# A change to a kernel

A Trainium2 kernel in raw Bass for eight cores. Each change is traced through the code before it is run; then its result is given, and at the end why.

## The inputs

From the reference program:

~~~python
kernel_name = 'mk_conv_preact_d2_conv_nchw512_ab1c07'
_drawn_inputs = setup_inputs
def setup_inputs(seed: int = 0):
    np.random.seed(seed)
    _w = jnp.asarray
    def _rec_inputs():
        import jax
        import jax.numpy as jnp
        _gk = jax.random.key(seed)
        x = -0.0002928 + 1 * jax.random.normal(jax.random.fold_in(_gk, 1), (8, 512, 32, 32), jnp.float32)
        return x
    x = _rec_inputs()
    def _L0_conv_setup():
        import jax, jax.numpy as jnp
        import numpy as np
        DIM = 512
        NUM_HEADS = 8
        KEY_DIM = 64
        VALUE_DIM = 64
        key = jax.random.key(seed)
        k1, k2, k3, k4, k5 = jax.random.split(key, 5)
        s = DIM ** (-0.5)
        x = jax.random.normal(k1, (8, DIM, 32, 32), dtype=jnp.float32)
        query_proj = jax.random.normal(k2, (NUM_HEADS, KEY_DIM, DIM), dtype=jnp.float32) * s
        key_proj = jax.random.normal(k3, (DIM, KEY_DIM), dtype=jnp.float32) * s
        value_proj = jax.random.normal(k4, (DIM, VALUE_DIM), dtype=jnp.float32) * s
        out_proj = jax.random.normal(k5, (DIM, NUM_HEADS, VALUE_DIM), dtype=jnp.float32) * s
        return {'x': x, 'query_proj': query_proj, 'key_proj': key_proj, 'value_proj': value_proj, 'out_proj': out_proj}
    _L0_conv_all = _L0_conv_setup()
    _L0_conv_in = {k: v for k, v in _L0_conv_all.items() if k in ('query_proj', 'key_proj', 'value_proj', 'out_proj', )}
    del _L0_conv_all
    def _L1_conv_setup():
        import jax, jax.numpy as jnp
        import numpy as np
        key = jax.random.key(seed)
        k1, k2, k3, k4, k5 = jax.random.split(key, 5)
        B, Cin, H, W = (64, 512, 28, 28)
        Cout, Rout, Rin, KH, KW = (512, 128, 128, 3, 3)
        scale = 0.05
        return {'x': jax.random.normal(k1, (B, Cin, H, W), dtype=jnp.float32), 'first_factor': jax.random.normal(k2, (Rin, Cin), dtype=jnp.float32) * scale, 'core_tensor': jax.random.normal(k3, (Rout, Rin, KH, KW), dtype=jnp.float32) * scale, 'last_factor': jax.random.normal(k4, (Cout, Rout), dtype=jnp.float32) * scale, 'bias': jax.random.normal(k5, (Cout,), dtype=jnp.float32) * scale}
    _L1_conv_all = _L1_conv_setup()
    _L1_conv_in = {k: v for k, v in _L1_conv_all.items() if k in ('first_factor', 'core_tensor', 'last_factor', 'bias', )}
    del _L1_conv_all
    return {
        "x": x,
        "L0_conv_query_proj": _L0_conv_in["query_proj"],
        "L0_conv_key_proj": _L0_conv_in["key_proj"],
        "L0_conv_value_proj": _L0_conv_in["value_proj"],
        "L0_conv_out_proj": _L0_conv_in["out_proj"],
        "L1_conv_first_factor": _L1_conv_in["first_factor"],
        "L1_conv_core_tensor": _L1_conv_in["core_tensor"],
        "L1_conv_last_factor": _L1_conv_in["last_factor"],
        "L1_conv_bias": _L1_conv_in["bias"],
    }
def setup_inputs(seed=0):
    import zlib
    import numpy as np
    out = dict(_drawn_inputs(seed))
    spreads = {}
    factors = {}
    for name, (base, spread) in spreads.items():
        noise = np.random.default_rng([zlib.crc32(name.encode()), seed]).standard_normal(out[name].shape)
        drawn = base * np.exp(spread * noise) if base else spread * noise
        out[name] = jnp.asarray(drawn.astype(out[name].dtype))
    for name, factor in factors.items():
        out[name] = (out[name] * factor).astype(out[name].dtype)
    return out
~~~

## The kernel

This version passes the check below. Parts that the changes do not touch are left out, as marked.

~~~python
from contextlib import ExitStack
import concourse.bass as bass
from concourse import mybir
F32 = mybir.dt.float32
F32R = mybir.dt.float32r
ALU = mybir.AluOpType
ACT = mybir.ActivationFunctionType
AX = mybir.AxisListType
P = 128
HALF = 512
EPS = 1e-5
def build_program(nc, x, kvq_w, query_w, out_w, first_w, core_w, last_w, bias_w, out):
    _, C, HGT, WID = x.shape
    N = HGT * WID
    CT = C // P
    PAIRS = 1 + query_w.shape[1]
    RANK = last_w.shape[0]
    TAPS = core_w.shape[1] // RANK
    KW = 3
    HALVES = N // HALF
    GROUP = C // 32
    KD = 64
    assert HALVES == 2 and WID == 32 and RANK == P and PAIRS * P == C and TAPS == KW * KW
    UNITS = PAIRS * HALVES
    SUBS = 2 * UNITS
    MT = N // P
    STEPS = MT // 2
    G = SUBS * STEPS
    QT = HALF // P
    LAG = 2
# ... lines 31 to 42 stand in the diff
    PIECES = [(0, HALF), (HALF, HALF // 2), (HALF + HALF // 2, HALF // 2)]
    RESULTS = len(PIECES) * CT
    LAST_WITHIN = {(1, 5): 0, (1, 8): 1, (2, 5): 4, (2, 8): 5}
    LAST_AFTER = [(), (2, 3), range(6, RESULTS)]
    ADDED_BY_POOL = (6, 7)
    STORED_BY_SYNC = [(0, 1), (1, 1), (2, 1), (3, 1), (4, 2), (8, 2), (10, 2)]
# ... lines 49 to 55 stand in the diff
            return ctx.enter_context(nc.sbuf_tensor(name, shape, dt))
        def sem(name):
            return ctx.enter_context(nc.semaphore(name))
        x1 = sb("x1", [P, CT, N])
        xh, xl = sb("xh", [P, CT, N], F32R), sb("xl", [P, CT, N], F32R)
        qa = sb("qa", [P, 2, 2, HALF], F32R)
        qb = sb("qb", [P, 2, 2, HALF], F32R)
        qs = sb("qs", [P, 2, 2, HALF], F32R)
        ka, kb = sb("ka", [P, N], F32R), sb("kb", [P, N], F32R)
        v1, v2 = sb("v1", [P, MT, P], F32R), sb("v2", [P, MT, P], F32R)
        pf = sb("pf", [P, 2, N])
        ph, pl = sb("ph", [P, 2, N], F32R), sb("pl", [P, 2, N], F32R)
        oth, otl = sb("oth", [P, CT, N], F32R), sb("otl", [P, CT, N], F32R)
        osum = sb("osum", [P, 2, HALF])
        rbc = sb("rbc", [P, 2, HALF])
        onorm = sb("onorm", [P, HALF])
        kvqh, kvql = sb("kvqh", [P, CT, 2 * P], F32R), sb("kvql", [P, CT, 2 * P], F32R)
        wqh, wql = sb("wqh", [P, PAIRS - 1, CT, P], F32R), sb("wql", [P, PAIRS - 1, CT, P], F32R)
        w1h, w1l = sb("w1h", [P, CT, P], F32R), sb("w1l", [P, CT, P], F32R)
        w2h, w2l = sb("w2h", [P, TAPS, P], F32R), sb("w2l", [P, TAPS, P], F32R)
        w3h, w3l = sb("w3h", [P, C], F32R), sb("w3l", [P, C], F32R)
        wo_raw = sb("wo_raw", [P, PAIRS, C])
        core_raw = sb("core_raw", [P, TAPS, P])
        first_raw = sb("first_raw", [P, CT, P])
        ident = sb("ident", [P, P])
# ... lines 81 to 84 left out
        nmax = sb("nmax", [P, 2, QT], F32R)
        sumt, rect = sb("sumt", [P, 2, QT]), sb("rect", [P, 2, QT])
# ... lines 87 to 89 left out
        last_raw = onorm[:]
        v_full, q_full = rbc[:, 0, :].rearrange("p (m n) -> p m n", n=KD), rbc[:, 1, :]
# ... lines 92 to 98 stand in the diff
        bounce = nc.dram_tensor("bounce", [2, HALF], F32, kind="Internal").ap()
        st = ctx.enter_context(nc.psum_tensor("st", [P, 2, 2, HALF], F32))
        ob = ctx.enter_context(nc.psum_tensor("ob", [P, 2, HALF], F32))
        ring = ctx.enter_context(nc.psum_tensor("ring", [P, 2, HALF], F32))
        st_bank = [st[:, 0, 0, :], st[:, 0, 1, :], st[:, 1, 0, :], st[:, 1, 1, :]]
# ... lines 104 to 110 stand in the diff
        kvq_loaded, wq_loaded = sem("kvq_loaded"), sem("wq_loaded")
        last_loaded, core_loaded = sem("last_loaded"), sem("core_loaded")
# ... lines 113 to 139 left out
        n1, n2 = Norm("n1", [(0, 2), (2, 4)]), Norm("n2", [(0, 1), (1, 2), (2, 3), (3, 4)])
        wq_hi, wq_lo = sem("wq_hi"), sem("wq_lo")
# ... lines 142 to 146 left out
        ring_made, max_read = sem("ring_made"), sem("max_read")
        k_lo_pool = sem("k_lo_pool")
        q0_hi, q0_copied, q0_lo = sem("q0_hi"), sem("q0_copied"), sem("q0_lo")
        q_hi, q_lo = sem("q_hi"), sem("q_lo")
        q_kept, v_kept = sem("q_kept"), sem("v_kept")
        q_spread, ql_spread = sem("q_spread"), sem("ql_spread")
        max_done, max_row = sem("max_done"), sem("max_row")
        st_made, exp_full, exp_hi = sem("st_made"), sem("exp_full"), sem("exp_hi")
        low_dve, low_pool = sem("low_dve"), sem("low_pool")
# ... lines 156 to 163 stand in the diff
        y_made, y_hi, y_lo = sem("y_made"), sem("y_hi"), sem("y_lo")
# ... lines 165 to 180 left out
        def max_tile(s, n):
            return (n % QT, n // QT) if s == 0 else (n // 2, n % 2)
        ring_items = [("queries", 0), ("queries", 1), ("max", 1, 0), ("max", 1, 1)]
# ... lines 184 to 190 stand in the diff
        counted = [("queries", 0)]
        for item in head:
# ... lines 193 to 198 left out
        def ring_bank(item):
            if item[:2] == ("max", 0):
                return first_max_bank[item[2] % 3]
            if item == ("queries", 2):
                return ob[:, 1, :]
            return ring[:, place[item] % 2, :]
# ... lines 205 to 210 left out
        def three_pass(pe, bank, hi_lo_pairs, first=True, final=True):
            last = None
            for n, (wh, wl, ah, al) in enumerate(hi_lo_pairs):
                pe.matmul(bank, wh, ah, start=(first and n == 0), stop=False)
                pe.matmul(bank, wl, ah, start=False, stop=False)
                last = pe.matmul(bank, wh, al, start=False, stop=(final and n == len(hi_lo_pairs) - 1))
# ... lines 217 to 223 stand in the diff
            return n // HALVES, half(n % HALVES)
# ... lines 225 to 234 left out
        def _(sp):
# ... lines 236 to 241 left out
            sp.dma_start(wq_raw, query_w).then_inc(wq_loaded, 16)
            sp.dma_start(last_raw, last_w).then_inc(last_loaded, 16)
            sp.dma_start(core_raw[:].rearrange("p t n -> p (t n)"), core_w).then_inc(core_loaded, 16)
            sp.dma_start(wo_raw[:], out_w).then_inc(wo_loaded, 16)
            sp.dma_start(first_raw[:], first_w).then_inc(first_loaded, 16)
# ... lines 247 to 254 stand in the diff
                    src = qs[a * 64:a * 64 + 64, u % 2, 0, :].bitcast(F32)
                    sp.dma_start(qa[0:64, u % 2, a, :].bitcast(F32), src).then_inc(q_spread, 16)
                    sp.dma_start(qa[64:128, u % 2, a, :].bitcast(F32), src).then_inc(q_spread, 16)
            def spread_queries_low(u):
                sp.wait_ge(q_lo, u)
# ... lines 260 to 265 left out
            for s in range(SUBS + 1):
# ... lines 267 to 270 left out
                if (s - 1, 3) in QUERIES_AT:
                    spread_queries_high(QUERIES_AT[s - 1, 3])
                if s + 1 < SUBS:
# ... lines 274 to 280 stand in the diff
                    sp.wait_ge(rec_done, s)
                    sp.dma_start(bounce[r:r + 1, :].rearrange("o (p c) -> (o p) c", c=QT), rect[:, r, :]
                                 ).then_inc(rec_stored, 16)
                    sp.wait_ge(rec_stored, s * 16)
                    if s == 1:
                        sp.wait_ge(v_lo, 1)
                    sp.dma_start(rbc[0:64, r, :], bounce[r:r + 1, :].to_broadcast([64, HALF])
                                 ).then_inc(rec_spread, 16)
            for n, count in STORED_BY_SYNC:
# ... lines 290 to 296 stand in the diff
        def _(pool):
# ... lines 298 to 316 left out
            def inverse_deviation(norm, b):
                t = norm.batches[b]
                pool.wait_ge(norm.var_kept, b + 1)
                pool.tensor_tensor(norm.rstd[:, t], norm.gvar[:, t], neg_half[:, t], ALU.pow
                                   ).then_inc(norm.rstd_done, 1)
            def centre(norm, c, dst):
                pool.wait_ge(norm.mean_kept, norm.batch_of(c) + 1)
                if c > 0:
                    pool.wait_ge(norm.low_pool, c)
                pool.tensor_scalar(dst, x1[:, c, half(1)], norm.neg_mean[:, c:c + 1], 1.0, ALU.add, ALU.mult
                                   ).then_inc(norm.centred_done, 1)
            def centred_low(norm, c, src):
                pool.wait_ge(norm.centred_done, c + 1)
# ... lines 330 to 335 stand in the diff
                pool.tensor_tensor(dst_lo, src, dst_hi.bitcast(F32), ALU.subtract).then_inc(lo_done, 1)
# ... lines 337 to 356 left out
            for g in range(G):
# ... lines 358 to 373 left out
                if step in OUT_WEIGHTS_AT:
                    p = OUT_WEIGHTS_AT[step]
                    pool.wait_ge(ring_made, made["queries", PAIRS + p])
                    pool.wait_ge(wo_loaded, 16)
# ... lines 378 to 394 stand in the diff
                pool.wait_ge(last_copied, i + 1)
                pool.tensor_tensor(tile, last_kept[i], tile, ALU.add).then_inc(last_pool, 1)
        @block.scalar
        def _(act):
            def hi(dst, src, s):
                act.activation(dst, src, ACT.Copy).then_inc(s, 1)
            def centred_high(norm, c, halves=range(HALVES)):
                act.wait_ge(norm.mean_kept, norm.batch_of(c) + 1)
                for j in halves:
                    act.activation(xh[:, c, half(j)], x1[:, c, half(j)], ACT.Identity,
                                   bias=norm.neg_mean[:, c:c + 1]).then_inc(norm.high_done, 1)
            def scaled_high(norm, c, dst, src):
                act.activation(dst, src, ACT.Copy, scale=norm.rstd[:, c:c + 1]).then_inc(norm.w_hi, 1)
            def queries_high(u):
                item = ("queries", u)
                act.wait_ge(ring_made, made[item])
# ... lines 411 to 419 stand in the diff
                scaled_high(n1, c, kvqh[:, c, :], kvq_raw[:, c, :])
# ... lines 421 to 444 left out
            for rows in (slice(0, KD), slice(KD, P)):
# ... lines 446 to 488 stand in the diff
                scaled_high(n2, c, w1h[:, c, :], first_raw[:, c, :])
# ... lines 490 to 506 left out
        def _(pe):
            def group_mean(norm, b, bank):
                t = norm.batches[b]
                pe.wait_ge(norm.msum_done, b + 1)
                pe.matmul(bank[:, 0:t.stop - t.start], neg_avg[:], norm.msum[:, t], start=True, stop=True
                          ).then_inc(norm.mean_made, 1)
            def variance_within(norm, b, bank):
                t = norm.batches[b]
                pe.wait_ge(norm.stat_done, t.stop * HALVES)
                pe.matmul(bank[:, 0:(t.stop - t.start) * PARTS], neg_avg[:], norm.stats[:, t, :, 2], start=True, stop=False)
            def group_variance(norm, b, bank):
                t = norm.batches[b]
                cols = bank[:, 0:(t.stop - t.start) * PARTS]
                pe.wait_ge(norm.spread_done, b + 1)
                pe.matmul(cols, neg_avg[:], norm.spread[:, t, :].rearrange("p c q -> p (c q)"), start=False, stop=True
                          ).then_inc(norm.var_made, 1)
            def ring_bank_free(item):
                if item[:2] == ("max", 0):
                    if item[2] >= 3:
                        pe.wait_ge(max_read, item[2] - 2)
                    return
                n = place[item]
                if n < 2:
                    return
                kind, *rest = ring_items[n - 2]
                if item == ("max", 1, 0):
                    pe.wait_ge(q0_lo, 2)
                elif item == ("max", 1, 1):
                    pe.wait_ge(q_kept, 1)
                elif kind == "queries":
# ... lines 537 to 546 stand in the diff
                pair, j = unit_at(u)
                mm = three_pass(pe, ring_bank(("queries", u)),
# ... lines 549 to 561 left out
            def max_scores(s, n):
                item = ("max", s, n)
                ring_bank_free(item)
                if n == 0:
                    if s < 2:
                        pe.wait_ge(q0_hi, 2 * s + 1)
                    if s == 0:
                        pe.wait_ge(q0_copied, 1)
# ... lines 570 to 576 stand in the diff
                if i == 0 and g >= 2:
                    pe.wait_ge(exp_hi, g - 1)
# ... lines 579 to 592 stand in the diff
            def outputs(g, i):
                s, m = g // STEPS, 2 * (g % STEPS) + i
                bank, cols = ob[:, s % 2, :], half(i)
# ... lines 596 to 603 left out
                pe.wait_ge((low_dve, low_pool)[i], g + 1)
                mm = pe.matmul(bank, v1[:, m, :], pl[:, g % 2, cols], start=False, stop=(m == MT - 1))
# ... lines 606 to 613 stand in the diff
                pe.wait_ge(n2.w_hi, c + 1)
# ... lines 615 to 629 left out
            def warm_up(times, bank):
                for _ in range(times):
                    pe.matmul(bank, v1[:, 0, :], v1[:, 0:HALF // P, :].rearrange("p m n -> p (m n)"),
                              start=True, stop=True)
# ... lines 634 to 658 left out
            for kind, *item in head:
# ... lines 660 to 671 left out
                else:
                    pe.wait_ge(kv_kept, HALVES)
                    pe.wait_ge(max_read, 6)
# ... lines 675 to 680 stand in the diff
                if g < G and g != 1:
# ... lines 682 to 701 left out
                if (s, k) in PROJECT_AT:
                    n = PROJECT_AT[s, k]
                    ring_bank_free(("project", n))
# ... lines 705 to 710 stand in the diff
                if (s, k) in VAR_AT:
                    ring_bank_free(("var", VAR_AT[s, k]))
# ... lines 713 to 754 stand in the diff
                if c == 0:
# ... lines 756 to 789 left out
        def _(dve):
            def lo(dst, full, high, s):
                return dve.tensor_tensor(dst, full, high.bitcast(F32), ALU.subtract).then_inc(s, 1)
            def statistics(norm, n):
                c, j = n // HALVES, n % HALVES
                dve.bn_stats(norm.stats[:, c, 2 * j:2 * j + 2, :].rearrange("p a b -> p (a b)"),
                             x1[:, c, half(j)]).then_inc(norm.stat_done, 1)
# ... lines 797 to 810 left out
            def variance(norm, b, bank):
                t = norm.batches[b]
                dve.wait_ge(norm.var_made, b + 1)
                dve.tensor_reduce(norm.vsum[:, t],
                                  bank[:, 0:(t.stop - t.start) * PARTS].rearrange("p (c q) -> p c q", q=PARTS),
                                  AX.X, ALU.add).then_inc(norm.vsum_done, 1)
                dve.wait_ge(norm.vsum_done, b + 1)
                dve.tensor_scalar(norm.gvar[:, t], norm.vsum[:, t], -float(PARTS) / N, EPS, ALU.mult, ALU.add
                                  ).then_inc(norm.var_kept, 1)
            def centred_low(norm, c, j=0):
                dve.wait_ge(norm.high_done, 2 * c + j + 1)
                dve.scalar_tensor_tensor(xl[:, c, half(j)], x1[:, c, half(j)], norm.neg_mean[:, c:c + 1],
                                         xh[:, c, half(j)].bitcast(F32), ALU.add, ALU.subtract
                                         ).then_inc(norm.low_dve, 1)
            def scaled_low(norm, c, dst, src, high):
                dve.wait_ge(norm.rstd_done, norm.batch_of(c) + 1)
                dve.wait_ge(norm.w_hi, c + 1)
                dve.scalar_tensor_tensor(dst, src, norm.rstd[:, c:c + 1], high.bitcast(F32), ALU.mult, ALU.subtract
                                         ).then_inc(norm.w_lo, 1)
            def first_weights_low(c):
                scaled_low(n1, c, kvql[:, c, :], kvq_raw[:, c, :], kvqh[:, c, :])
            def queries_low(u):
                dve.wait_ge(q_hi, u)
# ... lines 834 to 844 stand in the diff
                lo(zl[:, start:start + length], z_bank[p][:, 0:length], zh[:, start:start + length], z_lo)
            def reduce_max(s, n):
                item = ("max", s, n)
                dve.wait_ge(ring_made, made[item])
# ... lines 849 to 852 left out
                                  negate=True).then_inc(max_read, 1)
# ... lines 854 to 860 stand in the diff
                dve.wait_ge(exp_hi, g + 1)
                if g >= 2:
                    dve.wait_ge(av_made, g - 1)
# ... lines 864 to 900 left out
            first_queries_low(0)
# ... lines 902 to 907 stand in the diff
                    ahead = ahead_tiles(s, k)
# ... lines 909 to 916 left out
                    if (s, k) == (0, 1):
# ... lines 918 to 936 stand in the diff
                        if t == 0:
                            dve.wait_ge(last_lo, 1)
# ... lines 939 to 948 stand in the diff
                        dve.wait_ge(ring_made, made["project", n])
                        dve.tensor_tensor(x1[:, c, cols], ring_bank(("project", n)), x1[:, c, cols], ALU.add
                                          ).then_inc(x1_done, 1)
# ... lines 952 to 957 left out
                    if (s, k) in SPREAD_AT:
# ... lines 959 to 1006 stand in the diff
                lo(yl[rows], y_bank[j].rearrange("p (r w) -> p r w", w=WID), yh[rows], y_lo)
            dve.wait_ge(bias_loaded, 16)
            z_low(0)
            for n in ADDED_BY_DVE:
                p, c, tile, bank = result(n)
# ... lines 1012 to 1027 left out
    core = np.asarray(L1_conv_core_tensor)
# ... lines 1029 to 1047 left out
~~~

## The check

Each version is built for the chip and then run in the instruction-level simulator with its race detector on. The run must end, and the outputs must be finite and agree with the reference within bounds. A version can fail by a data race, a semaphore race, a deadlock, NaN or inf, wrong values, a read of memory that it has not written, or a refusal by the build. The simulator fills memory that was never written with NaN and refuses most reads of bytes that still belong to an earlier tile.

## Change 1, to the kernel above

~~~diff
--- before.py
+++ after.py
@@ -31,12 +31,18 @@
     PARTS = 2 * HALVES
     PADW, PADH = WID + 2, HGT + 2
     ROWS = HALF // WID
+    BLK = HALF // 2
+    BROKEN = SUBS - 2
     QUERIES_AT = {(2 * u - 3, 3): u for u in range(3, UNITS)}
-    PROJECT_AT = {(13, 2): 0, (14, 0): 1, (14, 2): 2, (15, 0): 3}
-    STATS_AT = {(13, 3): 0, (14, 1): 1, (14, 3): 2, (15, 1): 3}
-    MSUM_AT = {(14, 1): 0, (15, 1): 1}
-    MEAN_AT, SPREAD_AT = {(14, 3): 0, (15, 3): 1}, {(14, 3): 0, (15, 3): 1}
-    VAR_AT, GVAR_AT = {(15, 1): 0, (16, 0): 1}, {(15, 1): 0, (16, 0): 1}
+    PROJECT_AT = {(12, 2): 0, (13, 0): 1, (13, 2): 2, (14, 0): 3}
+    PARTIAL_AT = {(15, 0): 4, (15, 1): 5}
+    STATS_AT = {(12, 3): 0, (13, 1): 1, (13, 3): 2, (14, 1): 3}
+    MSUM_AT = {(13, 1): 0, (14, 1): 1}
+    MEAN_AT, SPREAD_AT = {(13, 2): 0, (14, 2): 1}, {(13, 2): 0, (14, 2): 1}
+    VAR_AT, GVAR_AT = {(13, 3): 0, (14, 3): 1}, {(13, 3): 0, (14, 3): 1}
+    FACTOR_HIGH_AT, PIXELS_HIGH_AT = {(14, 3): 0, (15, 1): 1}, {(14, 3): [(0, 0)], (15, 0): [(0, 1), (1, 0)], (15, 1): [(1, 1)]}
+    FINISHED_LOW_AT = {(15, 0): 0, (15, 1): 1}
+    CENTRE_AT, CENTRED_LOW_AT = {(14, 3): 0, (15, 1): 1}, {(15, 0): 0, (15, 2): 1}
     OUT_WEIGHTS_AT = {(2 * p + 6, 0): p for p in range(PAIRS)}
     CORE_WEIGHTS_AT = {(0, 3): 0, (1, 1): 1, (1, 3): 2}
     LAST_WEIGHTS_AT = (0, 1)
@@ -49,7 +55,7 @@
     Z_LOW_AFTER = {1: 1, 5: 2}
     ADDED_BY_DVE = [n for n in range(RESULTS) if n not in ADDED_BY_POOL]
     WARM_BEFORE_MEAN, WARM_BEFORE_VARIANCE, WARM_BEFORE_PRODUCTS = (12, 4), 4, 2
-    WARM_BEFORE_LAST_VARIANCE, WARM_BEFORE_FIRST_FACTOR = 2, 1
+    WARM_BEFORE_FIRST_FACTOR = 2
     ctx = ExitStack()
     with ctx:
         def sb(name, shape, dt=F32):
@@ -92,7 +98,9 @@
         kv_full = osum[:].rearrange("p a b -> p (a b)")
         centred = osum[:, 0, :]
         last_kept = [pf[:, 0, 0:HALF // 2], pf[:, 0, HALF // 2:HALF]]
-        rect_wide = pf[:, 1, HALF:HALF + QT * KD].rearrange("p (t n) -> p t n", t=QT)
+        rect_wide = [core_raw[:, i * QT // 2:(i + 1) * QT // 2, :].rearrange("p a b -> p (a b)").rearrange(
+            "p (t n) -> p t n", t=QT) for i in range(2)]
+        late_centred, onorm_late = wo_raw[:, 0:CT - 1, :], wo_raw[:, PAIRS - 1, :]
         yh = ph[:].rearrange("p a b -> p (a b)")[:, 0:PADH * PADW].rearrange("p (r w) -> p r w", w=PADW)
         yl = pl[:].rearrange("p a b -> p (a b)")[:, 0:PADH * PADW].rearrange("p (r w) -> p r w", w=PADW)
         zh, zl = oth[:, 0, :], otl[:, 0, :]
@@ -104,7 +112,8 @@
         kv_bank = st_bank[0:2]
         v_bank = ob[:, 0, :].rearrange("p (m n) -> p m n", n=KD)
         first_max_bank = [st_bank[2], st_bank[3], ob[:, 0, :]]
-        sums_bank, rec_bank = ob[:, 0, :].rearrange("p (t n) -> p t n", t=QT), ob[0:KD, 1, :]
+        sums_bank = ob[:, 0, :].rearrange("p (t n) -> p t n", t=QT)
+        rec_bank = [ob[0:KD, 0, :], ob[0:KD, 1, :]]
         y_bank, z_bank = [ob[:, 0, :], ob[:, 1, :]], [*st_bank[0:2], ring[:, 0, :]]
         last_bank = [st_bank[2], st_bank[3], ob[:, 0, :], ob[:, 1, :]]
         x_loaded = [sem(f"x{c}_loaded") for c in range(CT)]
@@ -156,8 +165,8 @@
         av_made, o_kept = sem("av_made"), sem("o_kept")
         sums_turned, rec_done = sem("sums_turned"), sem("rec_done")
         rec_stored, rec_spread = sem("rec_stored"), sem("rec_spread")
-        last_sums_turned, last_rec_wide, last_rec_spread = (
-            sem(n) for n in ("last_sums_turned", "last_rec_wide", "last_rec_spread"))
+        late_sums, late_rec_wide, late_rec_spread = (
+            sem(n) for n in ("late_sums", "late_rec_wide", "late_rec_spread"))
         o_norm, o_hi, o_lo = sem("o_norm"), sem("o_hi"), sem("o_lo")
         op_made, x1_done = sem("op_made"), sem("x1_done")
         y_zeroed = sem("y_zeroed")
@@ -184,7 +193,8 @@
         for s in range(SUBS + 1):
             for k in range(STEPS):
                 ring_items += [("max",) + item for item in ahead_tiles(s, k)]
-                for kind, at in (("queries", QUERIES_AT), ("project", PROJECT_AT), ("mean", MEAN_AT), ("var", VAR_AT)):
+                for kind, at in (("queries", QUERIES_AT), ("project", PROJECT_AT), ("partial", PARTIAL_AT),
+                                 ("mean", MEAN_AT), ("var", VAR_AT)):
                     if (s, k) in at:
                         ring_items.append((kind, at[s, k]))
         place = {item: n for n, item in enumerate(ring_items)}
@@ -217,7 +227,23 @@
             return last
         def unit_slot(t, u):
             pair, j = unit_at(u)
-            return t[:, pair, :].rearrange("p (r c) -> p r c", r=2)[:, :, j * (HALF // 2):(j + 1) * (HALF // 2)]
+            return t[:, pair, half(j)]
+        def late_slot(t, i):
+            return t[:, PAIRS - 1, HALF + i * BLK:HALF + (i + 1) * BLK]
+        def pixels(t):
+            return t.rearrange("p (b c r) -> p b r c", b=2, r=2)
+        def tokens(t):
+            return t.rearrange("p (b r c) -> p b r c", b=2, r=2)
+        def max_rows(s):
+            return 16 * (s + max(0, s - BROKEN))
+        def sub_queries(t, rows, s):
+            if s < BROKEN:
+                return t[rows, (s // 2) % 2, s % 2, :]
+            return t[rows, (s // 2) % 2, :, (s % 2) * BLK:(s % 2 + 1) * BLK]
+        def max_queries(s, t):
+            if s < BROKEN:
+                return qa[:, (s // 2) % 2, s % 2, t::QT]
+            return qa[:, (s // 2) % 2, t // 2, (s % 2) * BLK + t % 2:(s % 2 + 1) * BLK:2]
         def half(j):
             return slice(j * HALF, (j + 1) * HALF)
         def piece(n):
@@ -247,8 +273,12 @@
             sp.dma_start(bias_col[:], bias_w).then_inc(bias_loaded, 16)
             def max_to_row(s):
                 sp.wait_ge(max_done, s + 1)
-                sp.dma_start(qb[64:65, (s // 2) % 2, s % 2, :].bitcast(F32), nmax[:, s % 2, :].bitcast(F32)
-                             ).then_inc(max_row, 16)
+                row = sub_queries(qb, slice(KD, KD + 1), s).bitcast(F32)
+                if s < BROKEN:
+                    sp.dma_start(row, nmax[:, s % 2, :].bitcast(F32)).then_inc(max_row, 16)
+                else:
+                    for a in range(2):
+                        sp.dma_start(row[:, a, :], nmax[:, s % 2, 2 * a:2 * a + 2].bitcast(F32)).then_inc(max_row, 16)
             def spread_queries_high(u):
                 sp.wait_ge(q_hi, u)
                 for a in range(2):
@@ -274,7 +304,7 @@
                     max_to_row(s + 1)
                 if (s - 1, 3) in QUERIES_AT:
                     spread_queries_low(QUERIES_AT[s - 1, 3])
-                if 1 <= s < SUBS:
+                if 1 <= s <= BROKEN:
                     r = (s - 1) % 2
                     sp.wait_ge(o_kept, s)
                     sp.dma_start(sumt[:, r, :], osum[64:65, r, :]).then_inc(sums_turned, 16)
@@ -290,7 +320,7 @@
                 sp.wait_ge(last_done, ADDED_BY_DVE.index(n + count - 1) + 1)
                 store(sp, n, count)
             sp.wait_ge(out_stored, (len(STORED_BY_SYNC) + 1) * 16)
-            sp.wait_ge(max_row, SUBS * 16)
+            sp.wait_ge(max_row, max_rows(SUBS))
             sp.wait_ge(q_spread, (UNITS - 1) * 64)
             sp.wait_ge(ql_spread, (UNITS - 1) * 32)
         @block.gpsimd
@@ -330,6 +360,10 @@
                 pool.wait_ge(norm.high_done, 2 * c + 2)
                 pool.tensor_tensor(xl[:, c, half(1)], src, xh[:, c, half(1)].bitcast(F32), ALU.subtract
                                    ).then_inc(norm.low_pool, 1)
+            def centre_late(c):
+                pool.wait_ge(n2.mean_kept, c + 1)
+                pool.tensor_scalar(late_centred[:, c, :], x1[:, c, half(1)], n2.neg_mean[:, c:c + 1], 1.0,
+                                   ALU.add, ALU.mult).then_inc(n2.centred_done, 1)
             def split(dst_hi, dst_lo, src, hi_done, lo_done, n):
                 pool.tensor_scalar(dst_hi, src, 1.0, 0.0, ALU.mult, ALU.add).then_inc(hi_done, 1)
                 pool.wait_ge(hi_done, n)
@@ -378,17 +412,18 @@
                     split(*query_weights(p), wo_raw[:, p, :].rearrange("p (t n) -> p t n", t=CT), wo_hi, wo_lo, p + 1)
                 if step in GVAR_AT:
                     inverse_deviation(n2, GVAR_AT[step])
+                if step in CENTRE_AT:
+                    centre_late(CENTRE_AT[step])
+                if step in CENTRED_LOW_AT:
+                    c = CENTRED_LOW_AT[step]
+                    centred_low(n2, c, late_centred[:, c, :])
             pool.wait_ge(av_made, G)
             for y in (yh, yl):
                 pool.memset(y[:, 0::PADH - 1, :].bitcast(F32), 0.0).then_inc(y_zeroed, 1)
                 pool.memset(y[:, 1:PADH - 1, 0::PADW - 1].bitcast(F32), 0.0).then_inc(y_zeroed, 1)
-            inverse_deviation(n2, 1)
-            for c in range(2):
-                centre(n2, c, pf[:, 1, 0:HALF])
-                centred_low(n2, c, pf[:, 1, 0:HALF])
-            centre(n2, 2, pf[:, 1, 0:HALF])
+            centre_late(2)
             inverse_deviation(n2, 2)
-            centred_low(n2, 2, pf[:, 1, 0:HALF])
+            centred_low(n2, 2, late_centred[:, 2, :])
             inverse_deviation(n2, 3)
             for i, n in enumerate(ADDED_BY_POOL):
                 _, _, tile, _ = result(n)
@@ -411,9 +446,9 @@
                 if u > 2:
                     act.wait_ge(q_lo, u - 2)
                     act.wait_ge(q_spread, (u - 2) * 64)
-                hi(qs[:, u % 2, 0, :], ring_bank(item), q_hi)
+                hi(tokens(qs[:, u % 2, 0, :]), pixels(ring_bank(item)), q_hi)
             def first_queries_high(a, rows):
-                hi(qa[rows, 0, a, :], ring_bank(("queries", 0))[a * 64:a * 64 + 64], q0_hi)
+                hi(tokens(qa[rows, 0, a, :]), pixels(ring_bank(("queries", 0))[a * 64:a * 64 + 64]), q0_hi)
             def first_weights_high(c):
                 act.wait_ge(kvq_loaded, 16)
                 act.wait_ge(n1.rstd_done, n1.batch_of(c) + 1)
@@ -446,43 +481,50 @@
                 first_queries_high(1, rows)
             queries_high(1)
             act.wait_ge(n1.w_lo, CT)
-            hi(q_full, ring_bank(("queries", 1)), q_kept)
+            hi(tokens(q_full), pixels(ring_bank(("queries", 1))), q_kept)
             act.wait_ge(v_turned, 1)
             hi(v1[:, :, 0:KD], v_bank, v_hi)
             hi(v_full, v_bank, v_kept)
             queries_high(2)
-            for s in range(SUBS + 3):
+            def keep_outputs(s):
+                act.wait_ge(av_made, (s + 1) * STEPS)
+                if s >= 2:
+                    act.wait_ge(o_norm, s - 1)
+                hi(osum[:, s % 2, :], ob[:, s % 2, :], o_kept)
+            for s in range(SUBS):
                 for k in range(STEPS):
                     g = s * STEPS + k
-                    if s < SUBS:
-                        act.wait_ge(st_made, g + 1)
-                        if g == 0:
-                            act.wait_ge(wq_lo, CT)
-                        if g >= 2:
-                            act.wait_ge(low_dve, g - 1)
-                            act.wait_ge(low_pool, g - 1)
-                        scores = st[:, g % 2, :, :].rearrange("p a b -> p (a b)")
-                        act.activation(pf[:, g % 2, :], scores, ACT.Exp).then_inc(exp_full, 1)
-                        if g >= 2:
-                            act.wait_ge(av_made, g - 1)
-                        act.activation(ph[:, g % 2, :], scores, ACT.Exp).then_inc(exp_hi, 1)
+                    if k == 2 and s >= 1:
+                        keep_outputs(s - 1)
+                    act.wait_ge(st_made, g + 1)
+                    if g == 0:
+                        act.wait_ge(wq_lo, CT)
+                    if g >= 2:
+                        act.wait_ge(low_dve, g - 1)
+                        act.wait_ge(low_pool, g - 1)
+                    scores = st[:, g % 2, :, :].rearrange("p a b -> p (a b)")
+                    act.activation(pf[:, g % 2, :], scores, ACT.Exp).then_inc(exp_full, 1)
+                    if g >= 2:
+                        act.wait_ge(av_made, g - 1)
+                    act.activation(ph[:, g % 2, :], scores, ACT.Exp).then_inc(exp_hi, 1)
                     if (s, k) in QUERIES_AT:
                         queries_high(QUERIES_AT[s, k])
-                    if k == 2 and 1 <= s <= SUBS:
-                        act.wait_ge(av_made, s * STEPS)
-                        if s >= 3:
-                            act.wait_ge(o_norm, s - 2)
-                        hi(osum[:, (s - 1) % 2, :], ob[:, (s - 1) % 2, :], o_kept)
-                    if k == 3 and s >= 3 and s % 2 == 1 and s - 2 < SUBS:
+                    if (s >= 3 and s % 2 == 1 and k == 3 and s < SUBS - 1) or (s, k) == (SUBS - 1, 2):
                         u = (s - 2) // 2
                         act.wait_ge(o_norm, 2 * (u + 1))
-                        hi(unit_slot(oth, u), onorm[:].rearrange("p (r c) -> p r c", r=2), o_hi)
-                    if (s, k) == (SUBS, 3):
+                        hi(unit_slot(oth, u), onorm[:], o_hi)
+                    if (s, k) in FACTOR_HIGH_AT:
+                        c = FACTOR_HIGH_AT[s, k]
                         act.wait_ge(first_loaded, 16)
-                        for c in range(2):
-                            act.wait_ge(n2.rstd_done, c + 1)
-                            scaled_high(n2, c, w1h[:, c, :], first_raw[:, c, :])
-                            centred_high(n2, c)
+                        act.wait_ge(n2.rstd_done, c + 1)
+                        scaled_high(n2, c, w1h[:, c, :], first_raw[:, c, :])
+                    for c, j in PIXELS_HIGH_AT.get((s, k), ()):
+                        centred_high(n2, c, (j,))
+            act.wait_ge(o_norm, SUBS - 1)
+            hi(late_slot(oth, 0), onorm_late[:, 0:BLK], o_hi)
+            keep_outputs(SUBS - 1)
+            act.wait_ge(o_norm, SUBS)
+            hi(late_slot(oth, 1), onorm_late[:, BLK:HALF], o_hi)
             for c in range(2, CT):
                 centred_high(n2, c)
                 act.wait_ge(n2.rstd_done, c + 1)
@@ -537,10 +579,10 @@
                     pe.wait_ge(q_lo, rest[0])
                 elif kind == "max":
                     pe.wait_ge(max_read, 2 * QT * rest[0] + rest[1] + 1)
-                elif kind == "project":
+                elif kind in ("project", "partial"):
                     pe.wait_ge(x1_done, rest[0] + 1)
                 elif kind == "mean":
-                    pe.wait_ge(n2.mean_kept, rest[0] + 1)
+                    pe.wait_ge(n2.dev_done, rest[0] + 1)
                 else:
                     pe.wait_ge(n2.vsum_done, rest[0] + 1)
             def queries_tile(u, c):
@@ -570,7 +612,7 @@
                     if s >= 2:
                         pe.wait_ge(q_spread, s // 2 * 64)
                 t, j = max_tile(s, n)
-                pe.matmul(ring_bank(item), qa[:, (s // 2) % 2, s % 2, t::QT],
+                pe.matmul(ring_bank(item), max_queries(s, t),
                           ka[:, half(j)], start=True, stop=True).then_inc(ring_made, 1)
             def scores(g, i):
                 s, m = g // STEPS, 2 * (g % STEPS) + i
@@ -579,14 +621,14 @@
                 if i == 0 and g == 0:
                     pe.wait_ge(kb_done, HALVES)
                 bank = st[:, g % 2, i, :]
-                pe.matmul(bank, ka[:, m * P:(m + 1) * P], qa[:, (s // 2) % 2, s % 2, :], start=True, stop=False)
+                pe.matmul(bank, ka[:, m * P:(m + 1) * P], sub_queries(qa, slice(0, P), s), start=True, stop=False)
                 if i == 0 and g % STEPS == 0:
                     if s < 2:
                         pe.wait_ge(q0_lo, s + 1)
                     else:
                         pe.wait_ge(ql_spread, s // 2 * 32)
-                    pe.wait_ge(max_row, (s + 1) * 16)
-                mm = pe.matmul(bank, kb[0:65, m * P:(m + 1) * P], qb[0:65, (s // 2) % 2, s % 2, :],
+                    pe.wait_ge(max_row, max_rows(s + 1))
+                mm = pe.matmul(bank, kb[0:65, m * P:(m + 1) * P], sub_queries(qb, slice(0, KD + 1), s),
                                start=False, stop=True)
                 if i == 1:
                     mm.then_inc(st_made, 1)
@@ -606,8 +648,7 @@
                 if i == 1:
                     mm.then_inc(av_made, 1)
             def project_out(n, bank, pairs):
-                c, r = n // 2, n % 2
-                tok = slice(r * HALF + c * P, r * HALF + (c + 1) * P)
+                tok = slice(n * P, (n + 1) * P)
                 return three_pass(pe, bank, [(oth[:, p, tok], otl[:, p, tok], *query_weights(p))
                                              for p in pairs], pairs[0] == 0, pairs[-1] == PAIRS - 1)
             def first_factor_tile(c):
@@ -675,6 +716,22 @@
                     for m in range(MT):
                         mm = pe.transpose(v_bank[:, m, :], kv_full[KD:P, m * P:(m + 1) * P], ident[KD:P, KD:P])
                     mm.then_inc(v_turned, 1)
+            def late_bank(n):
+                return ring_bank(("partial", n)) if n < 6 else st_bank[n - 6]
+            def late_denominators(i):
+                pe.wait_ge(o_kept, BROKEN + i + 1)
+                if i == 1:
+                    pe.wait_ge(o_norm, SUBS - 1)
+                for t in range(QT):
+                    mm = pe.matmul(sums_bank[:, t, 0:1], osum[:, i, t * P:(t + 1) * P], ident[:, KD:KD + 1],
+                                   start=True, stop=True)
+                mm.then_inc(late_sums, 1)
+            def late_reciprocals(i):
+                pe.wait_ge(late_rec_wide, i + 1)
+                for t in range(QT):
+                    mm = pe.matmul(rec_bank[i][:, t * P:(t + 1) * P], rect_wide[i][:, t, :], ident[:],
+                                   start=True, stop=True)
+                mm.then_inc(late_rec_spread, 1)
             for g in range(G + LAG):
                 s, k = g // STEPS, g % STEPS
                 ahead = ahead_tiles(s, k)
@@ -705,6 +762,19 @@
                     pe.wait_ge(o_lo, PAIRS)
                     pe.wait_ge(wo_lo, PAIRS)
                     project_out(n, ring_bank(("project", n)), range(PAIRS)).then_inc(ring_made, 1)
+                if (s, k) in PARTIAL_AT:
+                    n = PARTIAL_AT[s, k]
+                    ring_bank_free(("partial", n))
+                    pe.wait_ge(o_lo, PAIRS + 2)
+                    project_out(n, ring_bank(("partial", n)), range(2))
+                if (s, k) == (SUBS - 1, 2):
+                    late_denominators(0)
+                if (s, k) == (SUBS - 1, 3):
+                    late_reciprocals(0)
+                if (s, k) == (SUBS, 0):
+                    pe.wait_ge(o_lo, PAIRS + 3)
+                    for n in (4, 5):
+                        project_out(n, late_bank(n), range(2, 3))
                 if (s, k) in MEAN_AT:
                     ring_bank_free(("mean", MEAN_AT[s, k]))
                     group_mean(n2, MEAN_AT[s, k], ring_bank(("mean", MEAN_AT[s, k])))
@@ -713,42 +783,31 @@
                     variance_within(n2, VAR_AT[s, k], ring_bank(("var", VAR_AT[s, k])))
                     group_variance(n2, VAR_AT[s, k], ring_bank(("var", VAR_AT[s, k])))
             def last_pair(n):
-                project_out(n, st_bank[n % 4], range(PAIRS - 1, PAIRS)).then_inc(op_made, 1)
-            pe.wait_ge(o_lo, UNITS - 1)
-            pe.wait_ge(exp_hi, G)
-            project_out(4, st_bank[0], range(PAIRS - 1))
-            pe.wait_ge(o_kept, SUBS)
-            for t in range(QT):
-                mm = pe.transpose(sums_bank[:, t, 0:KD], osum[KD:P, 1, t * P:(t + 1) * P], ident[KD:P, KD:P])
-            mm.then_inc(last_sums_turned, 1)
-            project_out(5, st_bank[1], range(PAIRS - 1))
-            pe.wait_ge(last_rec_wide, 1)
-            for t in range(QT):
-                mm = pe.matmul(rec_bank[:, t * P:(t + 1) * P], rect_wide[:, t, :], ident[:], start=True, stop=True)
-            mm.then_inc(last_rec_spread, 1)
-            project_out(6, st_bank[2], range(PAIRS - 1))
-            project_out(7, st_bank[3], range(1))
+                project_out(n, late_bank(n), range(PAIRS - 1, PAIRS)).then_inc(op_made, 1)
             pe.wait_ge(o_lo, UNITS)
             last_pair(4)
             last_pair(5)
-            project_out(7, st_bank[3], range(1, PAIRS - 1))
+            late_denominators(1)
+            pe.wait_ge(exp_hi, G)
+            project_out(6, late_bank(6), range(2))
+            late_reciprocals(1)
+            project_out(6, late_bank(6), range(2, PAIRS - 1))
+            project_out(7, late_bank(7), range(1))
+            group_mean(n2, 2, st_bank[2])
+            variance_within(n2, 2, st_bank[3])
+            pe.wait_ge(o_lo, UNITS + 1)
             last_pair(6)
+            project_out(7, late_bank(7), range(1, PAIRS - 1))
+            group_variance(n2, 2, st_bank[3])
             last_pair(7)
-            pe.wait_ge(n2.vsum_done, 2)
-            group_mean(n2, 2, ring[:, 0, :])
-            variance_within(n2, 2, ring[:, 1, :])
             first_factor_tile(0)
-            group_variance(n2, 2, ring[:, 1, :])
+            group_mean(n2, 3, ring[:, 0, :])
+            variance_within(n2, 3, ring[:, 1, :])
             first_factor_tile(1)
-            pe.wait_ge(n2.mean_kept, 3)
-            group_mean(n2, 3, ring[:, 0, :])
-            pe.wait_ge(n2.vsum_done, 3)
-            variance_within(n2, 3, ring[:, 1, :])
-            warm_up(WARM_BEFORE_LAST_VARIANCE, st_bank[3])
             group_variance(n2, 3, ring[:, 1, :])
+            first_factor_tile(2)
             warm_up(WARM_BEFORE_FIRST_FACTOR, st_bank[3])
-            for c in range(2, CT):
-                first_factor_tile(c)
+            first_factor_tile(3)
             def last_factor(n):
                 p, c, _, bank = result(n)
                 w, pixels = slice(c * P, (c + 1) * P), slice(PIECES[p][0], sum(PIECES[p]))
@@ -834,11 +893,11 @@
                 dve.wait_ge(q_lo, u - 1)
                 if u > 2:
                     dve.wait_ge(ql_spread, (u - 2) * 32)
-                lo(qs[:, u % 2, 1, :], ring_bank(("queries", u)), qs[:, u % 2, 0, :], q_lo)
+                lo(tokens(qs[:, u % 2, 1, :]), pixels(ring_bank(("queries", u))), tokens(qs[:, u % 2, 0, :]), q_lo)
             def first_queries_low(a):
                 rows = slice(a * KD, a * KD + KD)
                 dve.wait_ge(q0_hi, 2 * a + 1)
-                lo(qb[0:KD, 0, a, :], ring_bank(("queries", 0))[rows], qa[rows, 0, a, :], q0_lo)
+                lo(tokens(qb[0:KD, 0, a, :]), pixels(ring_bank(("queries", 0))[rows]), tokens(qa[rows, 0, a, :]), q0_lo)
             def z_low(p):
                 start, length = PIECES[p]
                 dve.wait_ge(z_hi, p + 1)
@@ -854,7 +913,7 @@
             def join_max(s):
                 dve.wait_ge(max_read, 2 * QT * (s + 1))
                 if s >= 2:
-                    dve.wait_ge(max_row, (s - 1) * 16)
+                    dve.wait_ge(max_row, max_rows(s - 1))
                 dve.tensor_reduce(nmax[:, s % 2, :], nmax2[:], AX.X, ALU.min).then_inc(max_done, 1)
             def low(g):
                 dve.wait_ge(exp_full, g + 1)
@@ -902,6 +961,26 @@
             first_queries_low(1)
             reduce_max(1, 0)
             reduce_max(1, 1)
+            def finished_low(c):
+                scaled_low(n2, c, w1l[:, c, :], first_raw[:, c, :], w1h[:, c, :])
+                centred_low(n2, c)
+            def late_reciprocal(i):
+                dve.wait_ge(late_sums, i + 1)
+                dve.reciprocal(rect[:, i, :], sums_bank[:, :, 0]).then_inc(rec_done, 1)
+                dve.wait_ge(rec_done, BROKEN + i + 1)
+                dve.tensor_copy(rect_wide[i], rect[:, i, :].rearrange("p (t n) -> p t n", n=1).to_broadcast([P, QT, KD])
+                                ).then_inc(late_rec_wide, 1)
+            def late_normalised(i):
+                dve.wait_ge(late_rec_spread, i + 1)
+                for a in range(2):
+                    mm = dve.tensor_tensor(onorm_late[a * KD:(a + 1) * KD, i * BLK:(i + 1) * BLK],
+                                           osum[0:KD, i, a * BLK:(a + 1) * BLK], rec_bank[i][:, a * BLK:(a + 1) * BLK],
+                                           ALU.mult)
+                mm.then_inc(o_norm, 1)
+            def late_low(i):
+                dve.wait_ge(o_hi, UNITS + i)
+                dve.tensor_tensor(late_slot(otl, i), onorm_late[:, i * BLK:(i + 1) * BLK],
+                                  late_slot(oth, i).bitcast(F32), ALU.subtract).then_inc(o_lo, 1)
             for s in range(SUBS + 1):
                 for k in range(STEPS):
                     g = s * STEPS + k
@@ -918,19 +997,12 @@
                         queries_low(2)
                     if (s, k) in QUERIES_AT:
                         queries_low(QUERIES_AT[s, k])
-                    if k == 2 and s >= 4 and s % 2 == 0 and (s - 4) // 2 < UNITS - 1:
-                        u = (s - 4) // 2
+                    if (k == 2 and s >= 4 and s % 2 == 0 and s < SUBS) or (s, k) == (SUBS - 1, 3):
+                        u = (s - 4) // 2 if s < SUBS - 1 else UNITS - 2
                         dve.wait_ge(o_hi, u + 1)
-                        dve.tensor_tensor(unit_slot(otl, u), onorm[:].rearrange("p (r c) -> p r c", r=2),
-                                          unit_slot(oth, u).bitcast(F32), ALU.subtract).then_inc(o_lo, 1)
-                    if (s, k) == (SUBS, 2):
-                        dve.wait_ge(last_sums_turned, 1)
-                        dve.reciprocal(rect[:, 1, :], sums_bank[:, :, 0]).then_inc(rec_done, 1)
-                        dve.wait_ge(rec_done, SUBS)
-                        dve.wait_ge(low_pool, G)
-                        dve.tensor_copy(rect_wide, rect[:, 1, :].rearrange("p (t n) -> p t n", n=1).to_broadcast([P, QT, KD])
-                                        ).then_inc(last_rec_wide, 1)
-                    if k == 2 and 2 <= s < SUBS + 1:
+                        dve.tensor_tensor(unit_slot(otl, u), onorm[:], unit_slot(oth, u).bitcast(F32), ALU.subtract
+                                          ).then_inc(o_lo, 1)
+                    if k == 2 and 2 <= s < SUBS:
                         t = s - 2
                         rows = slice((t % 2) * 64, (t % 2) * 64 + 64)
                         dve.wait_ge(rec_spread, (t + 1) * 16)
@@ -939,10 +1011,13 @@
                         if t % 2 == 0 and t >= 2:
                             dve.wait_ge(o_hi, t // 2)
                             dve.wait_ge(o_lo, t // 2)
-                        dve.tensor_tensor(onorm[rows, :].rearrange("p (r c) -> p c r", r=2),
-                                          osum[0:64, t % 2, :].rearrange("p (c r) -> p c r", r=2),
-                                          rbc[0:64, t % 2, :].rearrange("p (c r) -> p c r", r=2),
-                                          ALU.mult).then_inc(o_norm, 1)
+                        dve.tensor_tensor(onorm[rows, :], osum[0:64, t % 2, :], rbc[0:64, t % 2, :], ALU.mult
+                                          ).then_inc(o_norm, 1)
+                    if (s, k) == (SUBS - 1, 2):
+                        late_reciprocal(0)
+                    if (s, k) == (SUBS, 0):
+                        late_normalised(0)
+                        late_low(0)
                     if (s, k) in PROJECT_AT:
                         n = PROJECT_AT[s, k]
                         c, cols = piece(n)
@@ -959,48 +1034,44 @@
                         spreads(n2, SPREAD_AT[s, k], ring_bank(("mean", SPREAD_AT[s, k])))
                     if (s, k) in GVAR_AT:
                         variance(n2, GVAR_AT[s, k], ring_bank(("var", GVAR_AT[s, k])))
-                    if k == 3 and 1 <= s < SUBS:
+                    if (s, k) in FINISHED_LOW_AT:
+                        finished_low(FINISHED_LOW_AT[s, k])
+                    if k == 3 and 1 <= s <= BROKEN:
                         t = s - 1
                         dve.wait_ge(sums_turned, (t + 1) * 16)
                         if t >= 2:
                             dve.wait_ge(rec_stored, (t - 1) * 16)
                         dve.reciprocal(rect[:, t % 2, :], sumt[:, t % 2, :]).then_inc(rec_done, 1)
-            def finished_low(c):
-                scaled_low(n2, c, w1l[:, c, :], first_raw[:, c, :], w1h[:, c, :])
-                centred_low(n2, c)
-            finished_low(0)
-            dve.wait_ge(last_rec_spread, 1)
-            dve.tensor_tensor(onorm[KD:P, :].rearrange("p (r c) -> p c r", r=2),
-                              osum[0:KD, 1, :].rearrange("p (c r) -> p c r", r=2),
-                              rec_bank.rearrange("p (c r) -> p c r", r=2), ALU.mult).then_inc(o_norm, 1)
-            finished_low(1)
-            dve.wait_ge(o_hi, UNITS)
-            dve.tensor_tensor(unit_slot(otl, UNITS - 1), onorm[:].rearrange("p (r c) -> p r c", r=2),
-                              unit_slot(oth, UNITS - 1).bitcast(F32), ALU.subtract).then_inc(o_lo, 1)
             def add_attention(n):
                 c, cols = piece(n)
                 dve.wait_ge(op_made, n - 3)
-                dve.tensor_tensor(x1[:, c, cols], st_bank[n % 4], x1[:, c, cols], ALU.add).then_inc(x1_done, 1)
-            for n in (4, 5):
-                add_attention(n)
+                dve.tensor_tensor(x1[:, c, cols], late_banks[n - 4], x1[:, c, cols], ALU.add).then_inc(x1_done, 1)
+            def late_statistics(n):
                 dve.wait_ge(x1_done, n + 1)
                 statistics(n2, n)
+            late_banks = [ring_bank(("partial", 4)), ring_bank(("partial", 5)), st_bank[0], st_bank[1]]
+            add_attention(4)
+            late_reciprocal(1)
+            add_attention(5)
+            late_statistics(4)
+            late_normalised(1)
+            late_statistics(5)
+            late_low(1)
             mean_sum(n2, 2)
-            for n in (6, 7):
-                add_attention(n)
-            spreads(n2, 2, ring[:, 0, :])
-            for n in (6, 7):
-                dve.wait_ge(x1_done, n + 1)
-                statistics(n2, n)
+            spreads(n2, 2, st_bank[2])
+            add_attention(6)
+            late_statistics(6)
+            variance(n2, 2, st_bank[3])
+            centred_low(n2, 2)
+            add_attention(7)
+            late_statistics(7)
             mean_sum(n2, 3)
-            variance(n2, 2, ring[:, 1, :])
+            scaled_low(n2, 2, w1l[:, 2, :], first_raw[:, 2, :], w1h[:, 2, :])
             spreads(n2, 3, ring[:, 0, :])
-            scaled_low(n2, 2, w1l[:, 2, :], first_raw[:, 2, :], w1h[:, 2, :])
             variance(n2, 3, ring[:, 1, :])
-            centred_low(n2, 2)
             centred_low(n2, 3)
+            centred_low(n2, 3, 1)
             scaled_low(n2, 3, w1l[:, 3, :], first_raw[:, 3, :], w1h[:, 3, :])
-            centred_low(n2, 3, 1)
             for j in range(HALVES):
                 dve.wait_ge(y_hi, j + 1)
                 rows = (slice(None), slice(1 + ROWS * j, 1 + ROWS * (j + 1)), slice(1, 1 + WID))
~~~

### Trace

1. Hunks in order.
- Constants: BROKEN=14; project/stats/mean/var moved earlier; PARTIAL_AT, FACTOR/PIXELS/CENTRE tables added.
- Views: `rect_wide` onto core_raw, `late_centred` and `onorm_late` onto wo_raw, `rec_bank` a list over ob.
- Semaphores late_* replace last_*; ring gains "partial".
- Helpers: unit_slot, late_slot, pixels/tokens, max_rows, sub_queries, max_queries.
- SP: max_to_row sends two DMAs for broken subs; the reciprocal bounce stops at s=14.
- Pool: centre_late inside the loop; tail shortened.
- ACT: permuted query copies; keep_outputs before the exps; late slots.
- PE: `dev_done` wait, new operands, token order, late denominators and reciprocals, new tail.
- DVE: permuted lows, late functions, new tail.

2. Sizes: UNITS=8, SUBS=16, STEPS=4, G=64. Does the token order agree? `pixels` reads b*256+2c+r; `tokens` writes b*256+r*128+c. Project n reads `slice(n * P, ...)`: half n//4, b=(n//2)%2, r=n%2, hence pixels 2*((n//2)*128+p)+r. The removed code read r*512+c*128+p from a parity-split layout, the same pixels. hi, lo and q_full are all permuted alike; keys keep their own order.

3. Max rows. Sub 14, t=3: `t // 2`=1, columns 1,3,...,255 of head 1's first block, 128 of them. nmax[p,0,3] goes through `2 * a:2 * a + 2` to row a=1, position 2p+1. This matches. For sub 2, `t::QT` with row 4p+t is unchanged.

4. Counts on max_row. max_rows(14)=224, (15)=256, (16)=288. SP issues 14*16+4*16=288. join_max(15) waits 224, for sub 13's read of nmax[:,1]. Could sub 14's increments stand in? Sub 14's DMAs follow its max tiles, the last of which PE issues after the first scores of sub 13, themselves behind `max_rows(s + 1)`=224. Thus sub 13 had landed. Sub 15's DMAs likewise follow PE's wait for 256. Row 15 writes columns 256 to 511 of each head while sub 14 reads 0 to 255, so they are disjoint.

5. Does row 14 overwrite rows still being read in slot 1? Subs 10 and 11 read it last; sub 14's last tiles are made in sub 13, later on PE, whose matmuls complete in order. Closed. Scores for sub 14 wait ql_spread 7*32 and q_spread 7*64, which cover both heads.

6. Ring near the end, assuming two max tiles at (13,3) and at (14,0), three at (14,1), one at (13,2) and at (14,2) and none later (ahead_tiles is left out). (13,2) one tile, project 2, mean 0; (13,3) A, B, var 0; (14,0) A, B, project 3; (14,1) three tiles; (14,2) one tile, mean 1; (14,3) var 1; then partial 4 and partial 5. Tile B of (13,3) waits dev_done 1, from spreads at DVE (13,2). B of (14,0) waits vsum_done 1, from DVE (13,3). Partial 4 waits dev_done 2; partial 5 waits vsum_done 2. Every wait looks backwards. No ring item follows the partials, so their missing ring_made increment cannot shift `made`. The body of spreads is left out; that dev_done counts once per batch after the bank read is not visible.

7. Statistics: project 0,1 at (12,2),(13,0), stats 0,1 at (12,3),(13,1), msum after stats at (13,1), mean at (13,2). Batch 1: project 3 (14,0), stats 3 and msum (14,1), mean (14,2), var (14,3). Project 0 waits o_lo 4 and wo_lo 4; pool's fourth split is at (12,0), after queries 7 of (11,3). Closed.

8. Output units. ACT writes oth units 0..5 at s=3..13, k=3, and unit 6 at (15,2) after o_norm 14, which DVE gives at (15,2). DVE lows are at s=4..14, then (15,3). o_hi reaches 7, then 8 and 9; `UNITS + i` waits 8 and 9. o_lo gives 7 for pair 2 at (16,0), 8 for n=4,5 and 9 for n=6,7. late_slot 0 is tokens 512..767, exactly n=4,5. unit_at is left out; units 0 to 3 being half 0 agrees with project's o_lo 4.

9. Does keep_outputs before the exps deadlock? At (15,2) it waits av_made 60, from PE g=61, and o_norm 13, from DVE (14,2). Neither needs scores 62 consumed. Sub 15's own copy waits av_made 64, from PE g=65; PE at (16,0) needs o_lo 7, not this copy. No cycle.

10. Late chain 0. PE (15,2) waits o_kept 15, then writes ob bank 0, while sub 15 accumulates in bank 1. `ident[:, KD:KD + 1]` over K=128 selects row 64; all of osum's rows are written. DVE reads sums, rec_done becomes 15 = `BROKEN + i + 1`, then rect_wide; PE (15,3) reuses bank 0 behind late_rec_wide. rect[:,0] was last read by sub 12's DMA; rec_spread 13*16 at (14,2) follows its rec_stored. rect[:,1] is covered by 14*16. The late output `[a*KD:(a+1)*KD]` takes columns a*256, the sub_queries order.

11. Late chain 1: `pe.wait_ge(o_norm, SUBS - 1)` guards bank 0, still read as rec_bank[0]; o_kept 16 guards bank 1. late_normalised increments only on its second half. The Trainium skill's PSUM page gives VectorE a strict FIFO, so the first half is issued earlier; it does not state finish order outright. Its VectorE page says an unheld next op can start early, but the second op starts behind the first and has the same size, and its output quadrant 64 differs from the first's 0, which holds it. Ordered.

12. Reused memory. core_raw was last read by pool in sub 1; DVE writes at (15,2), after av_made waits that trail pool's low_pool. wo_raw[:,3] was read before wo_lo 4, which PE required before project 0 and DVE saw by ring_made. wo_raw[:,0..2] is written by pool behind its waits for mean_kept, which trail PE's wait for wo_lo 4 and so cover its own reads. rect_wide is 2*128=4*64 elements. No new SBUF.

13. Early pixels. ACT writes xh at (14,3) and pool/DVE write xl at (15,0), after queries 7. high_done order (0,0),(0,1),(1,0),(1,1) fits 2c+j+1. w_hi 1 at (14,3) needs rstd 1 from pool (13,3); DVE (15,1) needs w_hi 2, ACT (15,1), rstd from pool (14,3). centred_done runs 0,1,2 and the separate slots dispense with low_pool.

14. Tail. PE: last pairs 4,5 (op_made 1,2), denominators, product 6, reciprocals, group_mean(2) waiting msum_done 3. DVE: add 4, reciprocal 1, add 5, stats 4, normalise, stats 5, late_low (o_hi 9), msum 3. No cycle. spreads(2) needs mean_made; PE's group_variance follows, then op_made 4 for add 7. Batch 3 in ring banks waits msum_done 4, after adds 4,5 read them. warm_up on st_bank[3] follows spread_done 4, which follows variance(2). The open group in st_bank[3] is not touched between variance_within and group_variance. Partial sums 4,5 keep their ring banks alone.

15. New operands: a moving operand of [128,2,256] against a 512-column bank, and PSUM reads with step 2 at fp32. Dim 0 carries the partitions in each, as the SBUF page asks. Whether the builder wants equal shapes is not printed. DVE has at most one PSUM tensor input throughout.

16. Weighing: no fault found. The riskiest new access is bank ob[:,0], shared by outputs, sums and reciprocals; o_kept 15, late_rec_wide and the o_norm 15 wait close it. What remains is dev_done's unseen position and the matmul shape check. The forecast is that it passes.

Verdict before the run: it passes the check (chance of passing: 84 in 100).

### Result

The version passed the check. It also gave the right result on a Trainium2 chip.

## Why change 1 passed

A near version failed with a data race:

~~~text
PsumBankConflict: PSUM bank conflict (core 0): PE WRITE(ring) and the earlier DVE READ(ring) both use PSUM bank 6, partitions 0-31, and nothing orders them: the earlier instruction is DVE instruction #268 and engine PE is only synchronized with DVE instructions through #267.
Prior Instruction I-3652 : DVE TensorTensor out=[dt.float32@n2_dm_set:[[16, 128], [1, 4]]] in=[dt.float32@n2_stats_set+1:[[48, 128], [3, 4]], dt.float32@ring_set:[[1024, 128], [1, 1], [0, 4]]] op=AluOpType.add  update:S[n2_dev_done]++1
[cut]
~~~

From that version to this one:

~~~diff
--- before.py
+++ after.py
@@ -583,5 +583,5 @@
                     pe.wait_ge(x1_done, rest[0] + 1)
                 elif kind == "mean":
-                    pe.wait_ge(n2.mean_kept, rest[0] + 1)
+                    pe.wait_ge(n2.dev_done, rest[0] + 1)
                 else:
                     pe.wait_ge(n2.vsum_done, rest[0] + 1)
~~~

A "mean" bank is read on DVE by the instruction that updates `n2_dev_done`, as the message shows. The instruction behind `mean_kept` likely reads it just before; both stand in left-out lines, likely in `spreads(n2, ...)`. The passing version frees the bank with `pe.wait_ge(n2.dev_done, rest[0] + 1)`.

The near version waited for `n2.mean_kept`. Its message names DVE instruction #268 as a TensorTensor add that reads `ring` in bank 6 and updates `n2_dev_done`, while PE was synchronized only through #267, likely the `mean_kept` instruction. PE could therefore write the bank during #268. The cut message does not name the PE item. Likely it is the second max tile issued after a mean: with `MEAN_AT` at (13,2), max tiles now follow, if `ahead_tiles` (left out) gives two at (13,3).

The rule comes from the PSUM page and the message: two engines on one bank and quadrant must be ordered, reads included, and a wait covers only instructions up to the one it counts. The `mean_kept` line also stood in the earlier passing kernel, where means sat at (14,3) and (15,3). The printed lines do not show which other wait covered the second read there. A collision on a chip would give error 1004 and wrong data. The near version on a chip: not run.

The trace in hindsight. The forecast was right. Step 6 decided it: the second tile after a mean waits `dev_done`, tile B of (14,0) waits `vsum_done` 1, partial 4 waits `dev_done` 2 and partial 5 `vsum_done` 2; all recount. It rested on a guess of the tiles per step and on the left-out body of `spreads`. The near message settles that `n2_dev_done` is updated by the instruction that reads `ring`, with one batch per channel tile. The pass settles the build's acceptance of the [128,2,256] operands in step 15. Step 16 ranked `ob` bank 0 as riskiest and `dev_done` only as a remaining doubt.

To carry over. When a schedule table moves items through a rotating set of PSUM banks, list every reader of each item and check that the wait freeing its bank counts the last reader, not the first.
